# A change to a kernel

A Trainium2 kernel in raw Bass. Each change is traced through the code before it is run; then its result is given, and at the end why.

## The inputs

From the reference program:

~~~python
kernel_name = 'mk_gnn_preln_d2_gnn_r8_59b4fa'
~~~

The reference program's inputs, by name, type and shape:

~~~text
x: float32 [6250, 128]
src: int32 [106250]
dst: int32 [106250]
edge_type_16: int32 [106250]
L0_gnn_W1: float32 [128, 128]
L0_gnn_b1: float32 [128]
L0_gnn_W2: float32 [128, 128]
L0_gnn_b2: float32 [128]
L1_gnn_edge_emb_W: float32 [16, 32]
L1_gnn_msg_W: float32 [128, 160]
L1_gnn_msg_b: float32 [128]
L1_gnn_upd_W: float32 [128, 128]
L1_gnn_upd_b: float32 [128]
L1_gnn_ln_g: float32 [128]
L1_gnn_ln_b: float32 [128]
~~~

## The kernel

This version passes the check below. Parts that the changes do not touch are left out, as marked.

~~~python
import concourse.bass as bass
from concourse import mybir
from contextlib import ExitStack
P = 128
C = 8
GE = C * P
GROUPS_STEP = 4
STEPS_MAIN = 13
BLOCK_C = GROUPS_STEP * C
GROUPS = 2 * STEPS_MAIN * GROUPS_STEP
def gnn_program(nc, N, x, src, dst, first_dst, etype_cols, etype, W1T, b1, W2T, b2, embT, msgWT, msg_b,
                updWT, upd_b, ln_g, ln_b, out):
# ... lines 13 to 19 left out
    F = x.shape[1]
    TILES = x.shape[0] // P
# ... lines 22 to 24 left out
    LAYERS = 3
# ... lines 26 to 29 left out
    WINDOWS = TILES + 1
    COLS = WINDOWS * P + P
    UNITS = []
    while sum(map(len, UNITS)) < BUCKETS:
        at = sum(map(len, UNITS))
        UNITS.append(range(at, at + (7 if len(UNITS) < 4 else 6)))
    U, J = len(UNITS), 7
    R = 13
    assert sum(map(len, UNITS)) == BUCKETS == 4 * R and U % 2 == 0
    assert N + WIN_G <= COLS and N - 1 + WIN_B <= COLS
    HALVES = ((0, 4), (4, 3))
    STEP = 7
    STEPS = TILES // STEP
# ... lines 43 to 45 left out
    with ctx:
        def sb(name, shape, dt=fp32):
            return ctx.enter_context(nc.sbuf_tensor(name, shape, dt))
        def sem(name):
            return ctx.enter_context(nc.semaphore(name))
        def sems(name, n):
            return [sem(f"{name}{k}") for k in range(n)]
        tab = [nc.dram_tensor(f"table{k}", (TILES * P, F if k == 2 else K3 * F), fp32 if k == 2 else bf16,
                              kind="Internal").ap() for k in range(LAYERS)]
# ... lines 55 to 61 stand in the diff
        dst_all = sb("dst_all", [P, GROUPS * C], i32)
        base_all = sb("base_all", [P, GROUPS], i32)
        rel = sb("rel", [P, GROUPS * C])
# ... lines 65 to 111 left out
        agg = sb("agg", [P, COLS])
        x_or_cnt = sb("x_or_cnt", [P, COLS])
        cnt = x_or_cnt[:, :]
        xres = x_or_cnt[:, 0:TILES * F].rearrange("p (t f) -> p t f", f=F)
        htab = sb("htab", [P, TILES, K3 * F], bf16)
        stats = sb("stats", [P, TILES, 6])
# ... lines 118 to 123 stand in the diff
            n = 1
            for d in shape[1:]:
                n *= d
            a = region[0:shape[0], at // 4:(at + n * size + 3) // 4]
# ... lines 128 to 130 left out
            return a, at + (n * size + 3) // 4 * 4
        def carver(region):
            at = [0]
# ... lines 134 to 145 left out
        mean_T = [take([P, n * P]) for _, n in HALVES]
        hslot = [take([P, n, F]) for _, n in HALVES]
        rslot = [take([P, n, F]) for _, n in HALVES]
        oslot = [take([P, n, F]) for _, n in HALVES]
        has_in = [take([1, n * P]) for _, n in HALVES]
        rinv = [take([P, n * P]) for _, n in HALVES]
# ... lines 152 to 185 left out
        edges_in = sem("edges_in")
        x_in = sem("x_in")
        weights_in = sem("weights_in")
        consts = sem("consts")
        cleared = sem("cleared")
        dve_step = sem("dve_step")
        far_ready = sem("far_ready")
        far_known = sem("far_known")
        setup_done = sem("setup_done")
        type_rows_ready = sem("type_rows_ready")
        idx_ready = sems("idx_ready", 4)
        gathered = sems("gathered", 4)
        hot_ready = sems("hot_ready", 4)
        summed = sems("summed", 4)
        types_loaded = sems("types_loaded", 4)
        types_hot_ready = sems("types_hot_ready", 4)
        types_done = sems("types_done", 4)
        pre_ready = sems("pre_ready", 4)
        msgs_ready = sems("msgs_ready", 4)
        added = sems("added", 5)
        counted = sems("counted", 5)
        src_loaded = sems("src_loaded", U)
        src_hot_ready = sem("src_hot_ready")
        dst_hot_ready = sem("dst_hot_ready")
        unit_picked = sem("unit_picked")
        unit_summed = sem("unit_summed")
        pick_done = sems("pick_done", R)
        pick_read = sems("pick_read", R)
        messages_ready = sem("messages_ready")
        in_tile_ready = sem("in_tile_ready")
        before_done = sem("before_done")
        coded_ready = sem("coded_ready")
        table_done = sem("table_done")
        code_f_ready = sem("code_f_ready")
        code_T_done = sem("code_T_done")
        code_T_ready = sem("code_T_ready")
        code_T_stored = sem("code_T_stored")
        fb_idx = sem("fb_idx")
        fb_gathered = sem("fb_gathered")
        fb_types_in = sem("fb_types_in")
        fb_types_hot = sem("fb_types_hot")
        fb_types_done = sem("fb_types_done")
        fb_pre = sem("fb_pre")
        fb_msgs = sem("fb_msgs")
# ... lines 230 to 237 stand in the diff
        post_read = sems("post_read", 2)
        stats_ready = sem("stats_ready")
        std_ready = sem("std_ready")
        norm_ready = sem("norm_ready")
        h_ready = sems("h_ready", 2)
        rest_h = sems("rest_h", 2)
        second_h = sems("second_h", 2)
        parts_ready = sems("parts_ready", 2)
        tr_done = sems("tr_done", 2)
        tr_read = sems("tr_read", 2)
        y_done = sems("y_done", 2)
        z_ready = sems("z_ready", 2)
        scaled = sems("scaled", 2)
        out_ready = sems("out_ready", 2)
        stored = sems("stored", 2)
        out_stored = sems("out_stored", 2)
# ... lines 254 to 256 left out
        FB_ALL = GROUPS * WINDOWS
        block = ctx.enter_context(nc.Block())
        def loop(eng, n, step, peel=False):
            if peel:
                step(0, True)
            with eng.Fori(1 if peel else 0, n) as i:
                step(i, False)
        class Steps:
            def __init__(self, eng):
                self.eng, self.base, self.n = eng, 0, 0
            def done(self, ins):
                ins.then_inc(dve_step, 1)
                self.n += 1
            def wait(self):
                self.eng.wait_ge(dve_step, self.base + self.n)
            def loop(self, n, per, step, peel=False):
                start = self.base + self.n
                def one(i, first):
                    self.base, self.n = i * per + start, 0
                    step(i, first)
                    assert self.n == per, self.n
                loop(self.eng, n, one, peel)
                self.base, self.n = start + n * per, 0
        class Count:
# ... lines 281 to 300 left out
            def before(self, times=1):
                return self(times, 0)
        def tiles(i, h):
            t0, n = HALVES[h]
            return bass.ds(i * STEP + t0, n)
        def nodes(i, h):
            t0, n = HALVES[h]
            return bass.ds(i * (STEP * P) + t0 * P, n * P)
        part = lambda k: slice(k * F, (k + 1) * F)
# ... lines 310 to 314 left out
        def _(sp):
# ... lines 316 to 320 left out
            sp.dma_start(xres, x_v).then_inc(x_in, 16)
# ... lines 322 to 325 left out
            for k, b in enumerate((b1, b2, msg_b, upd_b)):
# ... lines 327 to 329 left out
            def store_codes(b, n):
                sp.wait_ge(code_T_ready, n)
                for k, to in enumerate((src_tab, type_tab)):
                    sp.dma_start(to[bass.ds(b, 1), :, :].rearrange("a t s -> (a t) s"), code_T[:, k * P:(k + 1) * P])\
# ... lines 334 to 369 stand in the diff
                        if layer == 0:
                            sp.wait_ge(code_T_stored, c(32, 32))
                        if not (c.none and u < 2):
                            sp.wait_ge(src_hot_ready, c.unit(u - 2))
                        slots = len(UNITS[u]) * P
                        flat = lambda t: t[bass.ds(b, 1), UNITS[u][0]:UNITS[u][-1] + 1, :].rearrange("a t s -> a (t s)")\
                            .broadcast_to
                        sp.dma_start(src_in[u % 2][:, 0:slots], flat(src_tab)([P, slots])).then_inc(src_loaded[u], 16)
                        if layer == 2:
                            sp.dma_start(btypes_in[u % 2][:, 0:slots], flat(type_tab)([K3 * TYPES, slots]))\
                                .then_inc(src_loaded[u], 16)
                        if layer == 2 and u % 2 == 0:
                            gi = u // 2
                            if gi > 1 or not first:
                                sp.wait_ge(types_hot_ready[(gi + 2) % 4], b if gi < 2 else b + 1)
                            load_types(types_in[gi % 2], b * GROUPS_STEP + (FIRST_GROUP + gi), types_loaded[gi])
# ... lines 386 to 391 stand in the diff
                def fb_step(g, first):
                    if not first:
# ... lines 394 to 400 stand in the diff
                    sp.dma_start(out_v[:, tiles(i, h), :], oslot[h]).then_inc(out_stored[h], 16)
            loop(sp, STEPS, store_out)
            for h in range(2):
# ... lines 404 to 406 left out
        def _(pool):
            def iota(to, pattern, base, mult):
                nc.gpsimd.iota(to, pattern, base=base, channel_multiplier=mult,
# ... lines 410 to 423 left out
            pool.wait_ge(cleared, 2)
            nc.gpsimd.affine_select(out=ident[:, :], in_=ident[:, :], compare_op=ALU.not_equal, fill=1.0,
# ... lines 426 to 437 stand in the diff
            def gather(layer, to, cols, done):
                for c in range(C):
# ... lines 440 to 446 stand in the diff
                    c = Count(pool, layer, b, first)
                    for gi in range(GROUPS_STEP):
                        table_complete(layer)
                        pool.wait_ge(idx_ready[gi], c.here())
# ... lines 451 to 456 stand in the diff
                    far_n = pool.value_load(flag[0:1, 0:1], min_val=0, max_val=P)
                with pool.If(far_n > 0):
                    def fb_step(g, first):
                        g1 = pool.snap(pool.to_reg(g + (layer * GROUPS + 1)))
                        table_complete(layer)
                        pool.wait_ge(fb_idx, g1)
# ... lines 463 to 469 stand in the diff
                    nc.gpsimd.tensor_tensor(oslot[h], oslot[h], xres[:, tiles(i, h), :], ALU.add).then_inc(out_ready[h], 1)
            loop(pool, STEPS, residual)
        @block.scalar
        def _(act):
            def normalise(i, h, to, func, inp, k):
                t0, n = HALVES[h]
                for j in range(n):
                    t = bass.ds(i * STEP + (t0 + j), 1)
                    last = nc.scalar.activation(to[h][:, j:j + 1, :], inp(j, t), func,
                                                bias=nmr[k][:, t], scale=rstd[k][:, t])
                return last
# ... lines 481 to 483 left out
                act.wait_ge(norm_ready, k)
            def first_parts(i, h, layer, what, value):
# ... lines 486 to 500 stand in the diff
                              else [(BUCKETS // R, k) for k in range(BUCKETS // R + 1)])
                    for u in range(U):
                        if layer < 2:
                            for j, t in enumerate(UNITS[u]):
                                act.wait_ge(pick_done[t % R], c.bucket(t))
                                nc.scalar.activation(picked[u % 2][:, j, :], pick_ps[t % 4], ACT.Copy)\
                                    .then_inc(pick_read[t % R], 1)
                            continue
                        act.wait_ge(unit_picked, c.unit(u, since=2))
                        if not (first and u < 2):
                            act.wait_ge(unit_summed, c.unit(u - 2))
                        m = len(UNITS[u])
                        nc.scalar.activation(messages[u % 2][:, 0:m, :], message_ps[u % 2][:, 0:m, :], ACT.Relu)\
                            .then_inc(messages_ready, 1)
                        if u in GROUP_HOT:
                            gi = GROUP_HOT.index(u)
                            act.wait_ge(pre_ready[gi], b + 1)
                            nc.scalar.activation(rows_f[gi % 2], rows_f[gi % 2], ACT.Relu).then_inc(msgs_ready[gi], 1)
                loop(act, B, step, peel=layer != 1)
                if layer == 2:
                    act.wait_ge(far_known, 1)
                    with act.If(act.value_load(flag[0:1, 0:1], min_val=0, max_val=P) > 0):
                        def fb_step(g, first):
# ... lines 524 to 552 stand in the diff
                    if not first:
                        act.wait_ge(post_read[h], i + STEPS)
                    normalise(i, h, hslot, ACT.Relu, x_tiles, 1).then_inc(h_ready[h], 1)
            loop(act, STEPS, input_again, peel=True)
            make_std(3)
            def last_rows(i, first):
                for h in range(2):
                    if not first:
                        act.wait_ge(scaled[h], i)
                    normalise(i, h, rslot, ACT.Identity, lambda j, t: hres[:, t, :], 2).then_inc(z_ready[h], 1)
            loop(act, STEPS, last_rows, peel=True)
        @block.tensor
        def _(pe):
# ... lines 566 to 570 left out
            def window_sum(layer, s):
                for c in range(C):
                    if layer == 2:
                        last = mm(sum_ps[s], rows_f[s][:, c, :], hot[s][:, c, :], c == 0, c == C - 1)
                        continue
                    for k in range(K3):
                        last = mm(sum_ps[s], rows[s][:, c, part(k)], hot_b[s][:, c, :],
# ... lines 578 to 582 left out
            def type_rows_of_group(s):
                for c in range(C):
                    last = mm(type_ps[:, c, :], types_hot[s][:, c * P:(c + 1) * P], type_rows[:, :])
                return last
            def sort_before(n, before):
                pe.wait_ge(in_tile_ready, n)
                if before is not None:
                    pe.wait_ge(code_T_ready, before)
                for c in range(BLOCK_C):
                    last = mm(before_ps, below[:, :], in_tile[:, :, c], c == 0, c == BLOCK_C - 1)
                last.then_inc(before_done, 1)
            def sort_table(n):
                pe.wait_ge(coded_ready, n)
                for c in range(BLOCK_C):
                    last = mm(table_ps, slot_hot[:, c, :], coded[:, :, c], c == 0, c == BLOCK_C - 1)
                last.then_inc(table_done, 1)
            def sort_turn(n):
                pe.wait_ge(consts, CONSTS)
                pe.wait_ge(code_f_ready, n)
                for k in range(2):
                    last = nc.tensor.transpose(code_T_ps[:, k * P:(k + 1) * P], code_f[:, k, :], ident[:, :])
# ... lines 604 to 614 left out
            def slot_sum(layer, u, j):
# ... lines 616 to 622 left out
                for k in range(K3):
                    last = mm(bsum_ps, picked[u % 2][:, j, part(k)], right, begin and k == 0, end and k == K3 - 1)
# ... lines 625 to 629 left out
            for layer in range(LAYERS):
                def unit(c, u):
# ... lines 632 to 639 left out
                    if layer == 2:
                        if u < U:
                            if not (c.first and u < 2):
                                pe.wait_ge(messages_ready, c.unit(u - 2, since=2))
                            for j in range(len(UNITS[u])):
                                last = pick(layer, c, u, j)
# ... lines 646 to 664 left out
                def step(b, first):
                    c = Count(pe, layer, b, first, [
                        [(1, 2), (16 * C, 16 * C)] + [(BUCKETS // R, k) for k in range(BUCKETS // R + 1)],
                        [(16 * C, 16 * C)] + [(BUCKETS // R, k) for k in range(BUCKETS // R + 1)],
                        [(U, k - 2 * B * U) for k in range(-1, U + 1)]][layer])
                    c.first_tile = pe.value_load(first_tile[0:1, bass.ds(b * GROUPS_STEP, 1)], min_val=0,
                                                 max_val=TILES - SPILL)
                    for u in range(U):
                        gi = GROUP_AFTER.index(u) if u in GROUP_AFTER else None
                        if layer == 2 and u in GROUP_HOT:
                            gt = GROUP_HOT.index(u)
                            pe.wait_ge(types_hot_ready[gt], b + 1)
                            if gt > 0 or not first:
                                pe.wait_ge(pre_ready[(gt - 1) % 4], b if gt == 0 else b + 1)
                            type_rows_of_group(gt % 2).then_inc(types_done[gt], 1)
                        unit(c, u)
                        if layer == 0 and u == 1:
                            sort_before(SORT_N(c), c(1, 1))
                        if layer == 0 and u == 5:
                            sort_table(SORT_N(c))
                        if layer == 0 and u == 6:
                            sort_turn(SORT_N(c))
                        if gi is None:
                            continue
                        pe.wait_ge(hot_ready[gi], c.here())
                        if not (c.none and gi == 0):
                            seen_at = c.before() if gi == 0 else c.here()
                            pe.wait_ge(added[(gi + 3) % 4], seen_at)
                            if layer == 0:
                                pe.wait_ge(counted[(gi + 3) % 4], seen_at)
                        if layer == 0:
                            window_count(gi % 2)
                        if layer == 2:
                            pe.wait_ge(msgs_ready[gi], b + 1)
                        else:
                            pe.wait_ge(gathered[gi], c.here(16 * C))
                        window_sum(layer, gi % 2).then_inc(summed[gi], 1)
                    unit(c, U)
# ... lines 703 to 728 left out
                def node_products(h, left, weight, bias, bias_left):
                    for j in range(HALVES[h][1]):
                        at = slice(j * P, (j + 1) * P)
                        mm(post_ps[h][:, j, :], left[h][:, at], weight[:, :], True, False)
                        last = mm(post_ps[h][:, j, :], bias_left(h, at), rows_b[0:1, bias, :], False, True)
                    return last
                def post(i, first):
                    for h in range(2):
                        pe.wait_ge(mean_ready[h], i * 2 + (layer * 2 * STEPS + 2) if layer < 2
                                   else i + (4 * STEPS + 1))
                        if layer == 0 and not first:
                            pe.wait_ge(h_ready[h], i * 2 + (2 * STEPS - 1))
                        if layer > 0 and not first:
                            pe.wait_ge(post_read[h], i + (layer - 1) * STEPS)
                        weight, bias = ((w1, 0), (w2, 1), (wu, 3))[layer]
                        node_products(h, mean_T, weight, bias,
                                      (lambda h, at: has_in[h][0:1, at]) if layer < 2 else (lambda h, at: ones[0:1, :]))\
                            .then_inc(post_done[h], 1)
                loop(pe, STEPS, post, peel=True)
                if layer == 1:
                    def source_part(i, first):
                        for h, (_, n) in enumerate(HALVES):
# ... lines 751 to 753 left out
                            for j in range(n):
                                last = nc.tensor.transpose(tr_ps[h][:, j * P:(j + 1) * P], hslot[h][:, j, :], ident[:, :])
                            last.then_inc(tr_done[h], 1)
                        for h in range(2):
                            pe.wait_ge(tr_read[h], i + 1)
                            if not first:
                                pe.wait_ge(h_ready[h], i * 2 + (4 * STEPS - 1))
                            node_products(h, mean_T, wm, 2, lambda h, at: ones[0:1, :]).then_inc(y_done[h], 1)
                    loop(pe, STEPS, source_part, peel=True)
        @block.vector
        def _(dve):
            steps = Steps(dve)
            V = nc.vector
            def chained(*instructions):
                for make in instructions:
                    steps.done(make())
                    steps.wait()
            def tile_stats(source, i, h):
                t0, n = HALVES[h]
                for j in range(n):
                    t = bass.ds(i * STEP + (t0 + j), 1)
                    last = V.bn_stats(stats[:, t, :], source[:, t, :])
                return last
            def mean_and_var():
                steps.wait()
                steps.done(V.tensor_tensor(mean[:, :], stats[:, :, 1], stats[:, :, 4], ALU.add))
                steps.done(V.tensor_tensor(std[:, :], stats[:, :, 1], stats[:, :, 4], ALU.subtract))
                steps.done(V.tensor_tensor(var[:, :], stats[:, :, 2], stats[:, :, 5], ALU.add))
                steps.wait()
                steps.done(V.tensor_single_scalar(mean[:, :], mean[:, :], 0.5, op=ALU.mult))
                steps.done(V.scalar_tensor_tensor(out=std[:, :], in0=std[:, :], scalar=0.25, in1=std[:, :],
                                                  op0=ALU.mult, op1=ALU.mult))
                steps.wait()
                V.scalar_tensor_tensor(out=var[:, :], in0=var[:, :], scalar=1.0 / F, in1=std[:, :],
                                       op0=ALU.mult, op1=ALU.add).then_inc(stats_ready, 1)
            def make_norm(k):
                dve.wait_ge(std_ready, k + 1)
# ... lines 791 to 806 stand in the diff
                    .then_inc(idx_ready[s], 1)
            per_group = lambda a: a[:, :].rearrange("p (g c) -> p g c", c=C)
            steps.done(V.tensor_tensor(per_group(rel), per_group(dst_all),
                                       base_all[:, :].unsqueeze(2).broadcast_to([P, GROUPS, C]), ALU.subtract))
# ... lines 811 to 814 left out
            chained(lambda: V.tensor_single_scalar(first_tile[:, :], base_all[:, :], 7, op=ALU.arith_shift_right),
                    lambda: V.tensor_single_scalar(first_tile[:, :], first_tile[:, :], TILES - SPILL, op=ALU.min),
# ... lines 817 to 837 left out
            def sort_before_tiles(n):
                dve.wait_ge(before_done, n)
                steps.wait()
                chained(lambda: V.tensor_tensor(prod, seen, before_ps.unsqueeze(2).broadcast_to([P, T, BC]), ALU.add))
                steps.done(V.tensor_tensor(prod, prod, in_tile, ALU.mult))
            def sort_ranks(b):
                steps.wait()
                chained(lambda: V.tensor_reduce(out=rank1[:, bass.ds(b * BC, BC)], in_=prod.rearrange("p t c -> p c t"),
                                                axis=AX.X, op=ALU.add))
            def sort_codes(b, k, own=None):
# ... lines 848 to 850 left out
                if k == 0:
                    steps.done(V.tensor_single_scalar(near, rank, float(P), op=ALU.is_le))
                    steps.done(V.tensor_single_scalar(beyond, rank, float(P), op=ALU.is_gt))
                    steps.wait()
# ... lines 855 to 867 left out
                if k == 1:
                    V.tensor_tensor(slot_hot, columns1_h[:, :].unsqueeze(1).broadcast_to([P, BC, P]),
                                    slot.unsqueeze(2).broadcast_to([P, BC, P]), ALU.is_equal).then_inc(coded_ready, 1)
# ... lines 871 to 888 left out
            dve.wait_ge(x_in, 16)
# ... lines 890 to 908 left out
            chained(lambda: V.tensor_copy(type_p[:, 0, :], product),
                    lambda: V.tensor_tensor(type_f[:, 0, :], product, type_p[:, 0, :], ALU.subtract),
                    lambda: V.tensor_copy(type_p[:, 1, :], type_f[:, 0, :]),
                    lambda: V.tensor_tensor(type_p[:, 2, :], type_f[:, 0, :], type_p[:, 1, :], ALU.subtract),
                    lambda: V.tensor_scalar(type_f[:, 0, :], type_p[:, 0, :], masks[:, 0:1], None, ALU.mult),
                    lambda: V.scalar_tensor_tensor(out=type_f[:, 1, :], in0=type_p[:, 1, :], scalar=masks[:, 1:2],
# ... lines 915 to 924 stand in the diff
                                       cols.unsqueeze(2).broadcast_to([P, C, P]), ALU.is_equal)
            def make_types_hot(s):
# ... lines 927 to 936 stand in the diff
                    if before is not None:
                        dve.wait_ge(added[n - 1], before)
                    V.tensor_tensor(agg[:, window], agg[:, window], ps, ALU.add).then_inc(added[n], 1)
                    if layer == 0:
                        if before is not None:
                            dve.wait_ge(counted[n - 1], before)
                        V.tensor_tensor(cnt[:, window], cnt[:, window], cps, ALU.add).then_inc(counted[n], 1)
                def group_add(gi, b, count, before):
                    dve.wait_ge(summed[gi], count)
                    window_add(gi, b * GROUPS_STEP + (FIRST_GROUP + gi), WIN_G, sum_ps[gi % 2], cnt_ps[gi % 2], before)
                def last_adds(b, count, unit):
# ... lines 948 to 953 stand in the diff
                        [(BUCKETS // R, k) for k in range(BUCKETS // R + 1)],
                        [(32, 32 - 2 * B * 16)] + [(U, k - 2 * B * U) for k in range(-1, U + 1)]][layer])
                    def source_hot(u):
# ... lines 957 to 960 left out
                        elif layer < 2 and not (c.none and u < 2):
# ... lines 962 to 968 left out
                    def destination_hot(u):
# ... lines 970 to 972 left out
                        for j, t in enumerate(UNITS[u]):
                            last = V.tensor_scalar(to[u % 2][:, j, :], numbers[:, :],
                                                   slot_dst[:, bass.ds(b * BUCKETS + t, 1)], None, ALU.is_equal)
                        last.then_inc(dst_hot_ready, 1)
                    def group_hot(gi):
                        g = b * GROUPS_STEP + (FIRST_GROUP + gi)
                        if not (c.none and gi < 2):
                            dve.wait_ge(summed[(gi + 2) % 4], c.before() if gi < 2 else c.here())
# ... lines 981 to 995 left out
                    for u in range(U):
# ... lines 997 to 1003 left out
                        if layer == 0:
# ... lines 1005 to 1014 left out
                            elif u == 4:
                                sort_codes(b + 1, 1, own)
                            elif u == 6:
                                sort_slots(b + 1, n)
                            elif u == 7:
                                sort_turned(b + 1, n, c(32, 32))
                        if u in rows_at:
# ... lines 1022 to 1027 stand in the diff
                    steps.loop(B, SORT_STEPS, main, peel=True)
                else:
                    loop(dve, B, main, peel=True)
# ... lines 1031 to 1033 left out
                if layer == 0:
# ... lines 1035 to 1037 left out
                    steps.wait()
# ... lines 1039 to 1042 left out
                    steps.wait()
                    at = halves[0][0]
# ... lines 1045 to 1066 left out
                with dve.If(far_n > 0):
                    ADDS = 3 * WINDOWS + 1
                    def fb_group(g, first):
# ... lines 1070 to 1078 left out
                        def fb_window(w, first):
                            at = g * WINDOWS + w + (layer * FB_ALL + 1)
                            dve.wait_ge(fb_added, g * ADDS + w * 3 + (layer * ADDS * GROUPS + 1))
                            make_hot(layer, 0, far_w[:, :]).then_inc(fb_hot, 1)
                            dve.wait_ge(fb_hot, at)
                            V.tensor_single_scalar(far_w[:, :], far_w[:, :], float(-P), op=ALU.add).then_inc(fb_added, 1)
                            dve.wait_ge(fb_summed, at)
                            window = bass.ds(w * P, P)
                            V.tensor_tensor(agg[:, window], agg[:, window], sum_ps[0], ALU.add).then_inc(fb_added, 1)
                            if layer == 0:
                                V.tensor_tensor(cnt[:, window], cnt[:, window], cnt_ps[0], ALU.add).then_inc(fb_added, 1)
                            else:
                                dve.engine_nop().then_inc(fb_added, 1)
# ... lines 1092 to 1122 stand in the diff
                            dve.wait_ge(h_ready[h], i + (6 * STEPS + 1))
                        V.tensor_tensor(to[:, tiles(i, h), :], post_ps[h][:, 0:n, :],
                                        xres[:, tiles(i, h), :] if layer == 1 else hslot[h], ALU.add).then_inc(post_read[h], 1)
# ... lines 1126 to 1134 stand in the diff
                    def transposed(i, first):
                        for h, (_, n) in enumerate(HALVES):
                            dve.wait_ge(tr_done[h], i + 1)
# ... lines 1138 to 1145 stand in the diff
                            V.tensor_tensor(xres[:, tiles(i, h), :], xres[:, tiles(i, h), :],
                                            b_all[:, :].unsqueeze(1).broadcast_to([P, n, F]), ALU.add)
                            dve.wait_ge(z_ready[h], i + (STEPS + 1))
                            if not first:
                                dve.wait_ge(out_stored[h], i * 16)
                            V.tensor_tensor(oslot[h], rslot[h], g_all[:, :].unsqueeze(1).broadcast_to([P, n, F]), ALU.mult)\
                                .then_inc(scaled[h], 1)
                    loop(dve, STEPS, scale, peel=True)
def kernel(**inputs):
# ... lines 1155 to 1159 left out
    N, F = a["x"].shape
# ... lines 1161 to 1192 left out
~~~

## The check

Each version is built for the chip and then run in the instruction-level simulator with its race detector on. The run must end, and the outputs must be finite and agree with the reference within bounds. A version can fail by a data race, a semaphore race, a deadlock, NaN or inf, wrong values, a read of memory that it has not written, or a refusal by the build. The simulator fills memory that was never written with NaN and refuses most reads of bytes that still belong to an earlier tile. The race detector takes semaphore waits and drains, with what follows from them, as order. Queue order serves between TensorE's matmuls and transposes, except in the row-tile case below; on another engine it does not order a compute instruction's write after an earlier compute instruction's read, whatever the distance. It also counts as data races, when nothing orders them, two engines on one PSUM bank and 32-partition quadrant, reads included; two matmuls from different row tiles of one tiling mode into one bank and quadrant; and two Pool instructions in which different Q7 cores both read or both write the same 16 partitions, the cores being counted from each operand's start partition. A wait on an engine's compute instruction covers its earlier compute instructions. Most reads of SBUF or PSUM bytes last written under another tensor's name are refused, padding included.

## Change 1, to the kernel above

~~~diff
--- before.py
+++ after.py
@@ -55,7 +55,9 @@
         tab_v = [t.rearrange("(t p) f -> p t f", p=P) for t in tab]
         src_tab = nc.dram_tensor("src_tab", (B + 1, BUCKETS, P), bf16, kind="Internal").ap()
         type_tab = nc.dram_tensor("type_tab", (B + 1, BUCKETS, P), bf16, kind="Internal").ap()
-        rinv_tab = nc.dram_tensor("rinv_tab", (1, TILES * P), fp32, kind="Internal").ap()
+        degree_tab = nc.dram_tensor("degree_tab", (P, TILES), fp32, kind="Internal").ap()
+        rinv_tab = nc.dram_tensor("rinv_tab", (P, TILES), fp32, kind="Internal").ap()
+        one_row = lambda t: t.rearrange("p t -> (p t)").rearrange("(a n) -> a n", a=1)
         x_v = x.rearrange("(t p) f -> p t f", p=P)
         out_v = out.rearrange("(t p) f -> p t f", p=P)
         src_all = sb("src_all", [P, (GROUPS + 2) * C], i32)
@@ -118,6 +120,8 @@
         mean = sb("mean", [P, TILES])
         var = sb("var", [P, TILES])
         std = sb("std", [P, TILES])
+        degree = sb("degree", [P, TILES])
+        at_least_1 = sb("at_least_1", [P, TILES])
         rstd = [sb(f"rstd{k}", [P, TILES]) for k in range(3)]
         nmr = [sb(f"nmr{k}", [P, TILES]) for k in range(3)]
         def carve(region, at, shape, dt, size):
@@ -230,8 +234,9 @@
         fb_hot = sem("fb_hot")
         fb_summed = sem("fb_summed")
         fb_added = sem("fb_added")
-        rinv_ready = sems("rinv_ready", 2)
-        rinv_stored = sems("rinv_stored", 2)
+        sums_cleared = sem("sums_cleared")
+        degree_ready = sem("degree_ready")
+        degree_moved = sem("degree_moved")
         rinv_loaded = sems("rinv_loaded", 2)
         mean_ready = sems("mean_ready", 2)
         post_done = sems("post_done", 2)
@@ -334,36 +339,25 @@
                         .then_inc(code_T_stored, 16)
             def load_types(to, g, done):
                 sp.dma_start(to, etype[bass.ds(g, 1), :, :].rearrange("a r e -> (a r) e")).then_inc(done, 16)
-            def store_table(layer):
-                def step(i, first):
-                    for h in range(2):
-                        if layer == 1:
-                            sp.wait_ge(rinv_ready[h], i + 1)
-                            sp.dma_start(rinv_tab[:, nodes(i, h)], rinv[h][0:1, :]).then_inc(rinv_stored[h], 16)
-                    for h, (_, n) in enumerate(HALVES):
+            def store_table(i, layer):
+                for h in range(2):
+                    if layer == 2:
+                        sp.wait_ge(h_ready[h], i * 2 + (layer * 2 * STEPS + 1))
+                    else:
                         sp.wait_ge(parts_ready[h], i + (layer * STEPS + 1))
-                        sp.dma_start(tab_v[layer][:, tiles(i, h), :], oslot[h] if layer == 2 else htab[:, tiles(i, h), :])\
-                            .then_inc(stored[h], 16)
-                loop(sp, STEPS, step)
-            def load_rinv(layer):
-                for h in range(2):
-                    sp.wait_ge(rinv_stored[h], 16 * STEPS)
+                    sp.dma_start(tab_v[layer][:, tiles(i, h), :], oslot[h] if layer == 2 else htab[:, tiles(i, h), :])\
+                        .then_inc(stored[h], 16)
+            def load_rinv(i, layer, first=False):
+                for h, (_, n) in enumerate(HALVES):
+                    if not first:
+                        sp.wait_ge(mean_ready[h], i * 2 + layer * 2 * STEPS if layer < 2 else i + 4 * STEPS)
+                    sp.dma_start(rinv[h], one_row(rinv_tab)[:, nodes(i, h)].broadcast_to([P, n * P])).then_inc(rinv_loaded[h], 16)
+            def load_all_rinv(layer):
                 sp.wait_ge(added[4], (layer + 1) * B)
-                def step(i, first):
-                    for h, (_, n) in enumerate(HALVES):
-                        if not first:
-                            sp.wait_ge(mean_ready[h], i * 2 + 2 * STEPS if layer == 1 else i + 4 * STEPS)
-                        sp.dma_start(rinv[h], rinv_tab[:, nodes(i, h)].broadcast_to([P, n * P])).then_inc(rinv_loaded[h], 16)
-                loop(sp, STEPS, step, peel=True)
+                loop(sp, STEPS, lambda i, first: load_rinv(i, layer, first), peel=True)
             store_codes(0, 1)
+            loop(sp, STEPS, lambda i, first: store_table(i, 0))
             for layer in range(LAYERS):
-                if layer == 2:
-                    load_rinv(1)
-                store_table(layer)
-                if layer == 1:
-                    for h in range(2):
-                        sp.wait_ge(rinv_ready[h], STEPS)
-                    sp.dma_start(xres, x_v).then_inc(x_in, 16)
                 def step(b, first):
                     c = Count(sp, layer, b, first, [(32, 32)] if layer == 0 else [])
                     for u in range(U):
@@ -386,6 +380,25 @@
                         if layer == 0 and u == U - 1:
                             store_codes(b + 1, b + 2)
                 loop(sp, B, step, peel=layer != 1)
+                if layer == 0:
+                    sp.wait_ge(degree_ready, 1)
+                    sp.dma_start(one_row(degree_tab), cnt[0:1, 0:TILES * P]).then_inc(degree_moved, 16)
+                    sp.wait_ge(degree_moved, 16)
+                    sp.dma_start(degree[:, :], degree_tab).then_inc(degree_moved, 16)
+                    sp.wait_ge(degree_ready, 2)
+                    sp.dma_start(rinv_tab, degree[:, :]).then_inc(degree_moved, 16)
+                    sp.wait_ge(degree_moved, 48)
+                    for i in range(3):
+                        load_rinv(i, 0, i == 0)
+                    with sp.Fori(3, STEPS) as i:
+                        load_rinv(i, 0)
+                        store_table(i - 3, 1)
+                    for i in range(STEPS - 3, STEPS):
+                        store_table(i, 1)
+                    sp.dma_start(xres, x_v).then_inc(x_in, 16)
+                elif layer == 1:
+                    load_all_rinv(1)
+                    loop(sp, STEPS, lambda i, first: store_table(i, 2))
             sp.wait_ge(far_known, 1)
             with sp.If(sp.value_load(flag[0:1, 0:1], min_val=0, max_val=P) > 0):
                 sp.wait_ge(added[4], LAYERS * B)
@@ -394,7 +407,7 @@
                         sp.wait_ge(fb_types_hot, g)
                     load_types(types_in[0], g, fb_types_in)
                 loop(sp, GROUPS, fb_step, peel=True)
-            load_rinv(2)
+            load_all_rinv(2)
             def store_out(i, first):
                 for h in range(2):
                     sp.wait_ge(out_ready[h], i + 1)
@@ -426,12 +439,13 @@
                                     base=0, pattern=[[-1, P]], channel_multiplier=1).then_inc(consts, 1)
             nc.gpsimd.affine_select(out=below[:, :], in_=below[:, :], compare_op=ALU.is_gt, fill=0.0,
                                     base=0, pattern=[[1, P]], channel_multiplier=-1).then_inc(consts, 1)
-            def second_parts(layer):
-                def step(i, first):
-                    for h in range(2):
-                        pool.wait_ge(rest_h[h], i + (layer * STEPS + 1))
-                        nc.gpsimd.tensor_copy(htab[:, tiles(i, h), part(1)], rslot[h]).then_inc(second_h[h], 1)
-                loop(pool, STEPS, step)
+            def clear_sums(layer):
+                nc.gpsimd.memset(agg[:, TILES * P:], 0.0).then_inc(sums_cleared, 1)
+                for i in range(STEPS):
+                    for h, (t0, n) in enumerate(HALVES):
+                        at = (i * STEP + t0) * P
+                        pool.wait_ge(mean_ready[h], i * 2 + (layer * 2 * STEPS + 1))
+                        nc.gpsimd.memset(agg[:, at:at + n * P], 0.0).then_inc(sums_cleared, 1)
             def table_complete(layer):
                 for h in range(2):
                     pool.wait_ge(stored[h], 16 * STEPS * (layer + 1))
@@ -440,7 +454,7 @@
                     nc.gpsimd.indirect_dma_start(
                         out=to[:, c, :], out_offset=None, in_=tab[layer],
                         in_offset=bass.IndirectOffsetOnAxis(ap=cols[:, c:c + 1], axis=0)).then_inc(done, 16)
-            second_parts(0)
+            nc.gpsimd.memset(agg[:, :], 0.0).then_inc(sums_cleared, 1)
             for layer in range(LAYERS):
                 to = rows_f if layer == 2 else rows
                 def step(b, first):
@@ -451,6 +465,10 @@
                         if not (c.none and gi < 2):
                             pool.wait_ge(summed[(gi + 2) % 4], c.before() if gi < 2 else c.here())
                         gather(layer, to[gi % 2], idx[gi % 2], gathered[gi])
+                        if c.none and gi == 1:
+                            for h in range(2):
+                                pool.wait_ge(h_ready[h], 2 * STEPS)
+                            nc.gpsimd.memset(cnt, 0.0).then_inc(sums_cleared, 1)
                 loop(pool, B, step, peel=layer == 0)
                 if layer == 0:
                     pool.wait_ge(far_known, 1)
@@ -463,7 +481,7 @@
                         gather(layer, to[0], fb_idx_cols, fb_gathered)
                     loop(pool, GROUPS, fb_step)
                 if layer < 2:
-                    second_parts(layer + 1)
+                    clear_sums(layer)
             def residual(i, first):
                 for h in range(2):
                     pool.wait_ge(scaled[h], i + 1)
@@ -486,15 +504,25 @@
                 what.then_inc(h_ready[h], 1)
                 act.wait_ge(h_ready[h], i * 2 + (layer * 2 * STEPS + 1))
                 nc.scalar.activation(htab[:, tiles(i, h), part(0)], value[h], ACT.Copy).then_inc(h_ready[h], 1)
+            def second_parts(i, layer):
+                for h in range(2):
+                    act.wait_ge(rest_h[h], i + (layer * STEPS + 1))
+                    nc.scalar.activation(htab[:, tiles(i, h), part(1)], rslot[h], ACT.Copy).then_inc(second_h[h], 1)
+            def table_steps(layer, step):
+                step(0, True, False)
+                with act.Fori(1, STEPS - 1) as i:
+                    second_parts(i - 1, layer)
+                    step(i, False, False)
+                second_parts(STEPS - 2, layer)
+                step(STEPS - 1, False, True)
+                second_parts(STEPS - 1, layer)
             x_tiles = lambda j, t: xres[:, t, :]
             act.wait_ge(consts, CONSTS)
             make_std(1)
-            def first_rows(i, first):
+            def first_rows(i, first, last):
                 for h in range(2):
-                    if not first:
-                        act.wait_ge(rest_h[h], i)
                     first_parts(i, h, 0, normalise(i, h, hslot, ACT.Relu, x_tiles, 0), hslot)
-            loop(act, STEPS, first_rows, peel=True)
+            table_steps(0, first_rows)
             for layer in range(LAYERS):
                 def step(b, first):
                     c = Count(act, layer, b, first, [(U, k - 2 * B * U) for k in range(-1, U + 1)] if layer == 2
@@ -524,29 +552,31 @@
                             act.wait_ge(fb_pre, g + 1)
                             nc.scalar.activation(rows_f[0], rows_f[0], ACT.Relu).then_inc(fb_msgs, 1)
                         loop(act, GROUPS, fb_step)
-                def layer0_rows(i, first):
+                def layer0_rows(i, first, last):
                     for h in range(2):
                         act.wait_ge(post_done[h], i + 1)
-                        act.wait_ge(rest_h[h], i + STEPS)
                         first_parts(i, h, 1, nc.scalar.activation(hslot[h], post_ps[h][:, 0:HALVES[h][1], :], ACT.Relu),
                                     hslot)
-                def layer1_rows(i, first):
+                def layer1_h(i, first):
                     for h in range(2):
                         if not first:
                             act.wait_ge(tr_done[h], i)
                         normalise(i, h, hslot, ACT.Relu, x_tiles, 1).then_inc(z_ready[h], 1)
+                def layer1_rows(i, first, last):
+                    if not last:
+                        layer1_h(i + 1, False)
                     for h in range(2):
                         act.wait_ge(y_done[h], i + 1)
                         if not first:
-                            act.wait_ge(rest_h[h], i + 2 * STEPS)
                             act.wait_ge(stored[h], i * 16 + 16 * 2 * STEPS)
                         first_parts(i, h, 2, nc.scalar.activation(oslot[h], post_ps[h][:, 0:HALVES[h][1], :], ACT.Copy),
                                     oslot)
                 if layer == 0:
-                    loop(act, STEPS, layer0_rows)
+                    table_steps(1, layer0_rows)
                 elif layer == 1:
                     make_std(2)
-                    loop(act, STEPS, layer1_rows, peel=True)
+                    layer1_h(0, True)
+                    table_steps(2, layer1_rows)
             act.wait_ge(added[4], LAYERS * B)
             def input_again(i, first):
                 for h in range(2):
@@ -791,16 +821,28 @@
                 chained(lambda: V.reciprocal(rstd[k][:, :], std[:, :]))
                 V.scalar_tensor_tensor(out=nmr[k][:, :], in0=mean[:, :], scalar=-1.0, in1=rstd[k][:, :],
                                        op0=ALU.mult, op1=ALU.mult).then_inc(norm_ready, 1)
-            def later_parts(i, layer, value, before=lambda i: None):
-                n = i + layer * STEPS
+            def rests(i, layer, value, first=False):
                 for h in range(2):
                     dve.wait_ge(h_ready[h], i * 2 + (layer * 2 * STEPS + 2))
+                    if not (first and layer == 0):
+                        dve.wait_ge(parts_ready[h], i + layer * STEPS)
                     V.tensor_tensor(rslot[h], value[h], htab[:, tiles(i, h), part(0)], ALU.subtract).then_inc(rest_h[h], 1)
+            def third_parts(i, layer):
                 for h in range(2):
-                    dve.wait_ge(second_h[h], n + 1)
+                    dve.wait_ge(second_h[h], i + (layer * STEPS + 1))
                     V.tensor_tensor(htab[:, tiles(i, h), part(2)], rslot[h], htab[:, tiles(i, h), part(1)], ALU.subtract)\
                         .then_inc(parts_ready[h], 1)
-                    dve.wait_ge(parts_ready[h], n + 1)
+            def table_steps(layer, step, value):
+                step(0, True)
+                step(1, False)
+                rests(0, layer, value, True)
+                with dve.Fori(2, STEPS) as i:
+                    step(i, False)
+                    third_parts(i - 2, layer)
+                    rests(i - 1, layer, value)
+                third_parts(STEPS - 2, layer)
+                rests(STEPS - 1, layer, value)
+                third_parts(STEPS - 1, layer)
             dve.wait_ge(edges_in, EDGE_LOADS)
             for s in range(2):
                 V.tensor_copy(idx[s][:, :], src_all[:, (FIRST_GROUP + s) * C:(FIRST_GROUP + s + 1) * C])\
@@ -915,10 +957,7 @@
                                                    in1=type_f[:, 0, :], op0=ALU.mult, op1=ALU.add))
             V.scalar_tensor_tensor(out=type_rows[:, :], in0=type_p[:, 2, :], scalar=masks[:, 2:3], in1=type_f[:, 1, :],
                                    op0=ALU.mult, op1=ALU.add).then_inc(type_rows_ready, 1)
-            loop(dve, STEPS, lambda i, first: later_parts(i, 0, hslot))
-            for h in range(2):
-                dve.wait_ge(h_ready[h], 2 * STEPS)
-            steps.done(V.memset(cnt, 0.0))
+            table_steps(0, lambda i, first: None, hslot)
             def make_hot(layer, s, cols):
                 to = hot[s][:, :, :] if layer == 2 else hot_b[s]
                 return V.tensor_tensor(to, (columns if layer == 2 else columns_b)[:, :].unsqueeze(1).broadcast_to([P, C, P]),
@@ -927,10 +966,6 @@
                 return V.tensor_scalar(types_hot[s], types_in[s], type_no[:, 0:1], None, ALU.is_equal)
             far_n = None
             for layer in range(LAYERS):
-                for h in range(2):
-                    if layer > 0:
-                        dve.wait_ge(mean_ready[h], layer * 2 * STEPS)
-                chained(lambda: V.memset(agg[:, :], 0.0))
                 def window_add(n, at, size, ps, cps, before):
                     base = dve.value_load(base_all[0:1, bass.ds(at, 1)], min_val=0, max_val=N)
                     window = bass.ds(base, size)
@@ -948,6 +983,7 @@
                     group_add(3, b, count, count)
                     dve.wait_ge(unit_summed, unit)
                     window_add(4, b * GROUPS_STEP, WIN_B, bsum_ps, bcnt_ps, count)
+                cleared_at = 2 if layer == 0 else 2 + layer * (2 * STEPS + 1)
                 def main(b, first):
                     c = Count(dve, layer, b, first, [(16, 16), (16 * C, 16 * C)] + [
                         [(1, 2), (32, 32)] + [(BUCKETS // R, k) for k in range(BUCKETS // R + 1)],
@@ -1022,6 +1058,8 @@
                             group_rows(rows_at.index(u))
                         if u - 1 in GROUP_AFTER[:3]:
                             gi = GROUP_AFTER.index(u - 1)
+                            if first and gi == 0:
+                                dve.wait_ge(sums_cleared, cleared_at)
                             group_add(gi, b, c.here(), None if c.none and gi == 0 else c.before() if gi == 0 else c.here())
                 rows_at = GROUP_HOT if layer == 2 else GROUP_AFTER
                 if layer == 0:
@@ -1092,31 +1130,26 @@
                         loop(dve, WINDOWS, fb_window)
                     loop(dve, GROUPS, fb_group)
                     dve.wait_ge(fb_added, (layer + 1) * ADDS * GROUPS)
-                def post(i, first):
-                    for h, (_, n) in enumerate(HALVES):
+                if layer == 0:
+                    dve.engine_nop().then_inc(degree_ready, 1)
+                    dve.wait_ge(degree_moved, 32)
+                    chained(lambda: V.tensor_single_scalar(at_least_1[:, :], degree[:, :], 1.0, op=ALU.max),
+                            lambda: V.reciprocal(at_least_1[:, :], at_least_1[:, :]))
+                    V.scalar_tensor_tensor(out=degree[:, :], in0=degree[:, :], scalar=1.0, in1=at_least_1[:, :],
+                                           op0=ALU.min, op1=ALU.mult).then_inc(degree_ready, 1)
+                def means(i, first):
+                    for h in range(2):
                         at = nodes(i, h)
                         if layer == 2 and first:
                             dve.wait_ge(y_done[h], STEPS)
                         elif layer > 0 or not first:
                             dve.wait_ge(post_done[h], i + layer * STEPS)
-                        if layer == 0:
-                            chained(lambda: V.tensor_single_scalar(mean_T[h], cnt[:, at], 1.0, op=ALU.max),
-                                    lambda: V.reciprocal(mean_T[h], mean_T[h]))
-                            if not first:
-                                dve.wait_ge(rinv_stored[h], i * 16)
-                            V.scalar_tensor_tensor(out=rinv[h], in0=cnt[:, at], scalar=1.0, in1=mean_T[h],
-                                                   op0=ALU.min, op1=ALU.mult).then_inc(rinv_ready[h], 1)
-                            dve.wait_ge(rinv_ready[h], i + 1)
-                        else:
-                            dve.wait_ge(rinv_loaded[h], i * 16 + 16 * ((layer - 1) * STEPS + 1))
+                        dve.wait_ge(rinv_loaded[h], i * 16 + 16 * (layer * STEPS + 1))
                         V.tensor_tensor(mean_T[h], agg[:, at], rinv[h], ALU.mult).then_inc(mean_ready[h], 1)
                         if layer < 2:
                             V.tensor_single_scalar(has_in[h], rinv[h][0:1, :], 0.0, op=ALU.is_gt).then_inc(mean_ready[h], 1)
-                    if layer == 0:
-                        later_parts(i, 1, hslot)
-                        return
+                def residual(i):
                     to = xres if layer == 1 else hres
-                    dve.wait_ge(x_in, 32)
                     for h, (_, n) in enumerate(HALVES):
                         dve.wait_ge(post_done[h], i + (layer * STEPS + 1))
                         if layer == 2:
@@ -1126,9 +1159,15 @@
                         dve.wait_ge(post_read[h], i + ((layer - 1) * STEPS + 1))
                         steps.done(tile_stats(to, i, h))
                 if layer == 0:
-                    steps.loop(STEPS, 4, post, peel=True)
+                    table_steps(1, means, hslot)
                     continue
-                steps.loop(STEPS, 2, post, peel=True)
+                dve.wait_ge(x_in, 32)
+                means(0, True)
+                with dve.Fori(1, STEPS) as i:
+                    means(i, False)
+                    residual(i - 1)
+                steps.n += 2 * (STEPS - 2)
+                residual(STEPS - 1)
                 mean_and_var()
                 make_norm(layer)
                 if layer == 1:
@@ -1138,8 +1177,7 @@
                             if not first:
                                 dve.wait_ge(y_done[h], i)
                             V.tensor_copy(mean_T[h], tr_ps[h][:, 0:n * P]).then_inc(tr_read[h], 1)
-                        later_parts(i, 2, oslot)
-                    loop(dve, STEPS, transposed, peel=True)
+                    table_steps(2, transposed, oslot)
                 else:
                     def scale(i, first):
                         for h, (_, n) in enumerate(HALVES):
~~~

### Trace

1. The diff, in order.
- Tables: `degree_tab` is added and `rinv_tab` becomes (P, TILES), both viewed flat by `one_row`.
- SBUF: `degree` and `at_least_1` are added.
- Semaphores: `rinv_ready` and `rinv_stored` (4) go; `sums_cleared`, `degree_ready` and `degree_moved` (3) come.
- SP: `store_table` takes a step, and its layer 2 waits on `h_ready`. `load_rinv` serves all layers. A degree round trip and a load/store pipeline are added, and the second x load moves.
- Pool: `second_parts` goes. It now clears `agg` and `cnt`.
- ACT: it takes `second_parts`. `layer1_h` runs one step ahead.
- DVE: `later_parts` is split into `rests` and `third_parts`. `post` is split into `means` and `residual`. The memsets go, and `cleared_at` and the degree arithmetic come.
- PE: unchanged.

2. Who zeroes the sums before the first add? Pool's first memset of `agg` makes `sums_cleared` 1. The `cnt` memset at b=0, gi=1 makes it 2. DVE waits `cleared_at = 2` before the first `group_add`. `clear_sums` adds 1+2S (S = STEPS), so layer 1 waits 3+2S and layer 2 waits 4+4S, which are the exact totals. `cnt` shares bytes with `xres`. Pool waits `h_ready[h]` at `2 * STEPS`, which follows every ACT read of x, and those follow the DVE statistics through `norm_ready`. The gather at gi=1 needs no add, so no cycle forms.

3. Does a clear overtake a read of `agg`? Pool waits `mean_ready[h]` at 2i+2S*layer+1, which the product that reads those columns increments. Its first trip waits 1 and its last 2S-1 in layer 0. A wait on DVE covers earlier DVE adds. The tail memset `agg[:, TILES * P:]` has no such wait. In layer 1 the last window adds may still run, so a window reaching past TILES*P would race. The printed assertion permits a window up to COLS, but the real window bases are not printed. This stays open as a data-dependent risk.

4. Degree round trip. DVE's `engine_nop` comes after the adds and sets `degree_ready` to 1. SP copies `cnt[0:1, 0:TILES * P]` to the flat table and waits 16. It loads [P, TILES], and DVE waits 32. The maximum and the reciprocal are chained through `dve_step`. The last product gives `degree_ready` 2, SP stores, and SP waits 48. Both tables use the same p-major view, so node order survives. The third DMA's increments cannot satisfy DVE's wait for 32, since they need `degree_ready` 2. The old code stored row 0 of `rinv`, which it computed from `cnt`, so the value keeps its meaning. The x reload follows `degree_moved` 16 and overwrites `cnt` only after its last read.

5. Layer 0 `rinv` pipeline. SP loads steps 0, 1 and 2; step 1 waits `mean_ready` 2 and step 2 waits 4. At i=3 it waits 6, then stores step 0 at `parts_ready` S+1. DVE at i=2 runs `means(2)`, `third_parts(0)`, `rests(1)`, so both waits are met. At i=S-1 SP waits 2S-2, met by `means(S-2)`, and stores step S-4. The last three stores follow. `rinv_loaded` is waited at 16(i+1) and never has two loads of one half in flight, because each later load waits for the read of the previous one.

6. Can the rotated ACT and DVE loops deadlock? In layer 0, `means(i)` needs `post_done` i. PE post(i-1) needs the ACT read of step i-2, after `second_parts(i-3)`, whose `rests(i-3)` ran in DVE trip i-2. `third_parts(i-2)` needs `second_parts(i-2)`, after `rests(i-2)` in trip i-1. `rests(i-1)` needs post(i-1), whose mean is done. First trip i=2: `rests(0)` precedes it. Last: `third_parts(S-2)`, `rests(S-1)`, `third_parts(S-1)`. No cycle.

7. Are the slots protected? `hslot` is rewritten after `second_parts(i-1)` has waited for `rest_h` of both halves. `rslot` is rewritten after `parts_ready[h]` at i+layer*S, which completes `third_parts(i-1)`. The ACT copy that read `rslot` is covered by `second_h`. An ACT Copy from fp32 SBUF to bf16 SBUF is legal.

8. The source part of layer 1. ACT issues h(0), h(1), then waits `y_done` 1. h(1) waits `tr_done` 1. DVE runs transposed 0 and 1, then `rests(0)`; transposed(1) needs z 2, already made. PE source(1) waits `h_ready` 4S+1 before its products, which is the `oslot` read of step 0. The next `oslot` write waits `stored` 16i+32S, and SP's store waits `h_ready` 4S+2i+1, the increment right after the write. At the last trip h(S) is skipped, so z totals S and the later `S + 1` still matches. The PE transposes may now run beside the ACT read of `post_ps`; the bank layout is left out.

9. Step counts. The traced loop holds one `residual`, so n gains 2. With `2 * (STEPS - 2)` more it equals 2(S-1) for S-1 trips, and the final call gives 2S. In layer 1 PE post(i) waits `post_read` i, made by `residual(i-1)`, which runs in trip i after `means(i)`. `means(i)` needs post(i-1) and its `rinv` load, which waits for `means(i-1)`, so there is no cycle.

10. What order went with the removed waits? Old `later_parts` ended with a wait on `parts_ready`. Now the final `third_parts` has none, while the Trainium skill warns against trusting DVE queue order for a read after a write. In layers 0 and 1 SP still waits `parts_ready` before its stores and the following `src_in` loads. In layer 2 SP waits only `h_ready`, so `src_in`, `btypes_in` and Pool's `rows_f` can be written while DVE still reads `rslot` or `oslot`. That is a race exactly if those share bytes of the carved region. The carving lines and PE's own wait before reading `htab` are left out, so no printed line proves overlap.

11. Space and limits. The new tiles are 2*TILES*4 bytes per partition, small, and one semaphore is saved. The memsets touch SBUF only. The DMAs have matching shapes.

12. Weighing. Every printed count closes, and the loops show no cycle. The riskiest accesses are the layer 2 loads that start on `h_ready` instead of `parts_ready`, and the unguarded tail clear. Both depend on lines or window bases not printed. For the new clears that overlap reads, `pool.wait_ge(mean_ready[h], ...)` closes the order, and `dve.wait_ge(sums_cleared, cleared_at)` closes the adds. The forecast is a pass, with a data race as the main alternative.

Verdict before the run: it passes the check (chance of passing: 60 in 100).

### Result

The version failed with a data race.

~~~text
RaceCondition: Single-core race (core 0)
READ(agg) without proper synchronization with prior op WRITE(agg) which is Pool instruction #870, but this READ is only synchronized with Pool instructions through #453.
Prior Instruction I-1346 :  PL Memset out=[dt.float32@agg_set+6272:[[6528, 128], [1, 256]]] mode=Const constant=0  update:S[sums_cleared]++1
Current Instruction I-8693 : DVE TensorTensor out=[dt.float32@agg_set:R[DVE_tmp_8696][[6528, 128], [1, 128]]] in=[dt.float32@agg_set:R[DVE_tmp_8696][[6528, 128], [1, 128]], dt.float32@banks_set:[[4096, 128], [1, 128]]] op=AluOpType.add  update:S[added2]++1
~~~

## Trying a fix

Step 3 found it: Pool #870 is the tail clear in `clear_sums(1)`, at column 6272, and I-8693 is a layer 1 `added2` add, ordered only through #453. The clear needs the `mean_ready` wait of its neighbours, so it moves behind them, in both layers.

~~~diff
--- before.py
+++ after.py
@@ -441,5 +441,4 @@
                                     base=0, pattern=[[1, P]], channel_multiplier=-1).then_inc(consts, 1)
             def clear_sums(layer):
-                nc.gpsimd.memset(agg[:, TILES * P:], 0.0).then_inc(sums_cleared, 1)
                 for i in range(STEPS):
                     for h, (t0, n) in enumerate(HALVES):
@@ -447,4 +446,5 @@
                         pool.wait_ge(mean_ready[h], i * 2 + (layer * 2 * STEPS + 1))
                         nc.gpsimd.memset(agg[:, at:at + n * P], 0.0).then_inc(sums_cleared, 1)
+                nc.gpsimd.memset(agg[:, TILES * P:], 0.0).then_inc(sums_cleared, 1)
             def table_complete(layer):
                 for h in range(2):
~~~

DVE increments `mean_ready` only after every window add and fallback add of the layer, so the moved clear follows them all. Each call still adds `2 * STEPS + 1`, so `cleared_at` still counts every clear, the tail included. No new wait exists to form a cycle. The run stopped in layer 1, so a hidden layer 2 race on carved slots, where SP waits `h_ready` instead of `parts_ready`, stays the main risk. A pass is more likely. Chance of passing: 80 in 100.

The patched version passed the check.

The run confirms that the moved tail clear satisfies the check; the patched version was not run on a chip. The patch cures the fault: the last `mean_ready` waits now order that clear after the layer's adds. The tail clear gives up only its early start. The try states `clear_sums(1)` as fact, but the message names no layer; the instruction numbers only fit it. The forecast's layer 2 race did not show.

## Why change 1 failed

The check's rule decides: two engines touch the same bytes and no wait orders them. Before the change, DVE cleared all of `agg` itself with `chained(lambda: V.memset(agg[:, :], 0.0))`, on the engine that does the adds, and for later layers after a wait on `mean_ready`.

The overlap is real on a chip too, but it is confined to columns from 6272 up. `means` reads `agg[:, at]` only through `nodes(i, h)`, which ends at 6272, so the printed code shows no harm to the output (not run).

The trace in hindsight. Step 3 found the place, then left the race as data-dependent. Step 12 listed the unguarded tail clear among the riskiest accesses, yet forecast a pass and named the `mean_ready` wait as closing the order for the new clears that overlap reads. That line stood after the tail memset, so it ordered nothing there.

The real window bases were treated as decisive and not bounded. The tail is part of `agg` only because windows spill into it: `base` may be as large as `max_val=N`, and `assert N + WIN_G <= COLS` makes room for a window there. Following the last block's gather at gi = 3, whose only wait on the sums is for `summed[1]`, would have shown that the add of group 2 can be pending.

Step 8 has a slip that did not matter here: `h_ready` at 4S+1 is the increment of the ACT instruction that reads `post_ps` and writes `oslot`, while the ACT read of `oslot` is the one that makes it 4S+2. Step 10's suspicion about layer 2 waiting on `h_ready` concerns lines that the patched version keeps, and the check did not refuse it.

To carry over. When clears move to another engine, check each clear separately against the last accumulation before it, including the one placed ahead of the loop's waits and covering only padding columns. A check that goes by bytes objects even where no output reads them.
